# A change to a kernel

A Trainium2 kernel in Tile. Each change is traced through the code before it is run; then its result is given, and at the end why.

## The inputs

The reference program's inputs, by name, type and shape:

~~~text
x: float32 [128, 32, 256]
ctx_2048: float32 [128, 257, 256]
mask_Bx1xSxS_fk0: float32 [128, 1, 32, 32]
L0_xattn_q_w: float32 [256, 256]
L0_xattn_q_b: float32 [256]
L0_xattn_k_w: float32 [256, 256]
L0_xattn_k_b: float32 [256]
L0_xattn_v_w: float32 [256, 256]
L0_xattn_v_b: float32 [256]
L0_xattn_k_img_w: float32 [256, 256]
L0_xattn_k_img_b: float32 [256]
L0_xattn_v_img_w: float32 [256, 256]
L0_xattn_v_img_b: float32 [256]
L0_xattn_o_w: float32 [256, 256]
L0_xattn_o_b: float32 [256]
L0_xattn_norm_q_w: float32 [256]
L0_xattn_norm_k_w: float32 [256]
L0_xattn_norm_k_img_w: float32 [256]
L0_attn_wq: float32 [256, 256]
L0_attn_wk: float32 [256, 256]
L0_attn_wv: float32 [256, 256]
L0_attn_wout: float32 [256, 256]
L0_attn_lambda_q1: float32 [64]
L0_attn_lambda_q2: float32 [64]
L0_attn_lambda_k1: float32 [64]
L0_attn_lambda_k2: float32 [64]
L0_attn_subln_weight: float32 [128]
L0_ffn_weight1: bfloat16 [704, 256]
L0_ffn_weight2: bfloat16 [704, 256]
L0_ffn_weight3: bfloat16 [256, 704]
L1_xattn_Wq: float32 [256, 256]
L1_xattn_Wk: float32 [256, 256]
L1_xattn_Wv: float32 [256, 256]
L1_xattn_Wo: float32 [256, 256]
L1_xattn_gate: float32 [1, 32, 1, 1]
L1_attn_Wq: float32 [256, 256]
L1_attn_Wk: float32 [256, 256]
L1_attn_Wv: float32 [256, 256]
L1_attn_Wo: float32 [256, 256]
L1_ffn_Wg: float32 [8, 256, 256]
L1_ffn_Wu: float32 [8, 256, 256]
L1_ffn_Wd: float32 [8, 256, 256]
L1_ffn_Wr: float32 [256, 8]
L1_ffn_temperature: float32 [1]
~~~

## The kernel

This version passes the check below. Parts that the changes do not touch are left out, as marked.

~~~python
# ... lines 1 to 6 stand in the diff
from concourse import mybir
from concourse._compat import with_exitstack
F32 = mybir.dt.float32
F16 = mybir.dt.float16
BF = mybir.dt.bfloat16
AF = mybir.ActivationFunctionType
ALU = mybir.AluOpType
AX = mybir.AxisListType
PSUM = bass.MemoryType.PSUM
# ... lines 16 to 20 left out
HD = (16, 8)
VW = (528, 544)
WS = 64.0
# ... lines 24 to 27 left out
TICK, WARM = 4096 / 1.2, 3060.0
QB = 3
IWS = 1.0 / WS
# ... lines 31 to 39 stand in the diff
    def put(name, a):
        nonlocal n
        a = np.asarray(a, np.float32).reshape(128, -1)
        at[name] = (n, a.shape[1])
        cols.append(a)
        n += a.shape[1]
    put("ident", np.eye(128))
    put("m2", (p[:, None] // 16) % 2 == np.arange(2))
# ... lines 48 to 58 stand in the diff
    put("bcos", np.repeat(c, 2, axis=1) * np.float32(IWS))
    put("bsin", np.stack([-sn, sn], -1).reshape(128, 64) * np.float32(IWS))
    inv = 1.0 / 10000.0 ** (np.arange(0, 8, 2, dtype=np.float32) / 8)
    fr = np.outer(np.arange(32, dtype=np.float32), inv)
    c, sn = np.cos(fr).astype(np.float32)[pos], np.sin(fr).astype(np.float32)[pos]
    put("dcos", np.concatenate([c, c], 1) * np.float32(IWS))
# ... lines 65 to 71 stand in the diff
class Est:
    LAT = {"pe": 196.0, "act": 150.0, "dve": 135.0, "pool": 75.0, "dma": 910.0}
    def __init__(self):
        self.busy = {k: ([], []) for k in ("pe", "act", "dve", "pool", "hw", "dma")}
        self.w, self.r, self.free, self.slots, self.rec = {}, {}, {}, {}, []
        self.end = self.pe = 0.0
        self.pl = []
# ... lines 79 to 89 left out
    def fit(self, e, t, d):
        S, D = self.busy[e]
# ... lines 92 to 108 left out
        for S, D in self.busy.values():
# ... lines 110 to 113 left out
    def cost(e, op, outs, ins):
        def n(a):
            return math.prod(a.shape[1:])
        def half(a):
            return mybir.dt.size(a.dtype) == 2 and a.space != PSUM
        o = outs[0]
# ... lines 120 to 125 stand in the diff
            ps = ins[0].space == PSUM
            d = (50.0 if ps else 92.0) + (127.0 if ps else 93.0) * (len(ins) > 1) + 0.84 * m
            return d + 100.0 * (len(outs) > 1) + 112.0 * (o.shape[0] in (32, 64))
# ... lines 129 to 157 left out
        (ps, pn), fr = a.ap[0], a.ap[1:]
# ... lines 159 to 163 left out
        hi = lo + 1
# ... lines 165 to 208 left out
        fin, end = end, end + self.LAT[e]
# ... lines 210 to 214 left out
        for n, (p0, p1, lo, hi) in Wr:
# ... lines 216 to 220 left out
        self.end = max(self.end, end)
# ... lines 222 to 228 left out
            ap = [x for x in list(a) + [v for q, v in k.items() if q != "accum_out"] if hasattr(x, "tensor")]
# ... lines 230 to 239 left out
        self.cm, self.name, self.bufs, self.est = cm, name, bufs, est
# ... lines 241 to 246 left out
    def tile(self, shape, dt, name, tag=None, bufs=None):
        kw = {k: v for k, v in (("tag", tag), ("bufs", bufs)) if v is not None}
        t = self.p.tile(shape, dt, name=name, **kw)
        key, n = (self.name, tag or name), t.tensor.name
        self.names.append(n)
        self.est.free[n] = self.floor
        if q_last := self.est.slots.get(key, ([], 1))[0][-1:]:
            self.est.prev[n] = q_last[0]
        q, b = self.est.slots.setdefault(key, ([], bufs or self.bufs))
        if len(q) >= b:
            self.est.free[n] = max(self.floor, self.est.last(q[-b]))
        q.append(n)
        del q[:-b]
        self.est.rec.append(key)
        return t
class Stream:
    def __init__(self, name, fn, n, bias=0.0, pace=0.0):
        self.name, self.fn, self.n, self.bias, self.pace = name, fn, n, bias, pace
# ... lines 265 to 269 left out
        est.rec, est.end, est.pe = [], 0.0, 0.0
# ... lines 271 to 291 left out
class Body:
    def __init__(self, ctx, tc, T, out, NB, stages):
        self.ctx, self.tc, self.T, self.out = ctx, tc, T, out
        self.est = Est()
        self.nc = Core(tc.nc, self.est)
        self.taken, self.held = set(), set()
        self.NB, self.NH, self.stages = NB, NB // HB, stages
        self.xt, self.qst, self.ue, self.st = {}, {}, {}, {}
        self.done = {}
    def pool(self, name, bufs=1, space=None, side=None):
# ... lines 302 to 305 left out
    def cst(self, name):
        o, n = CAT[name]
        return self.const[:, o:o + n]
    def tk(self, hold=False):
        free = [b for b in self.banks if b.tensor.name not in self.taken and b.tensor.name not in self.held]
        b = min(free, key=lambda b: self.est.last(b.tensor.name))
        n = b.tensor.name
        self.est.fresh(n)
        (self.held if hold else self.taken).add(n)
        return b
    def tkh(self):
        return self.tk().bitcast(F16)
    def mask(self, out, src, col, eng):
        if eng == "act":
            self.nc.scalar.activation(out, src, AF.Copy, scale=col)
        else:
            self.nc.vector.tensor_scalar(out, src, col, None, ALU.mult)
    def need(self, *keys):
        while not all(k in self.done for k in keys):
            yield None
        yield (max([self.done[k] for k in keys] + [0.0]),)
    def mark(self, *key):
        self.done[key] = self.est.end
    def pipeline(self, streams):
# ... lines 330 to 332 left out
        while live:
            D = est.busy["pe"][1]
            T = D[-1] if D else 0.0
# ... lines 336 to 353 left out
    def split_ps(self, ps, hi, lo, scale=None):
        nc = self.nc
        if scale is None:
            nc.scalar.copy(hi, ps)
            nc.vector.tensor_tensor(lo, ps, hi, ALU.subtract)
        else:
            nc.scalar.activation(hi, ps, AF.Copy, scale=scale)
# ... lines 361 to 367 stand in the diff
        if name in self.W:
            hi, lo = self.W[name]
        else:
            hi = pool.tile([128, 2, C], F16, name=name + "h")
            lo = pool.tile([128, 2, C], F16, name=name + "l")
        for c0 in range(0, C, 128):
# ... lines 374 to 384 left out
            nc.scalar.activation(hi[:, :, c], s3, AF.Copy, scale=WS)
            nc.vector.scalar_tensor_tensor(lo[:, :, c], s3, WS, hi[:, :, c], ALU.mult, ALU.subtract)
            yield "now"
        self.W[name] = (hi, lo)
    def load_w(self, pool, name, C, bufs=None, stage=None):
        nc = self.nc
        hi = pool.tile([128, 2, C], F16, name=name + "h", bufs=bufs)
        lo = pool.tile([128, 2, C], F16, name=name + "l", bufs=bufs)
        d = self.T[name].rearrange("p k c -> p (k c)")
        hf, lf = hi.rearrange("p k c -> p (k c)"), lo.rearrange("p k c -> p (k c)")
        SW = 512 if stage else 256
        for c0 in range(0, 2 * C, SW):
            n = min(SW, 2 * C - c0)
            st = stage.tile([128, SW], F32, name="wst", tag="fhid", bufs=2) if stage else self.stp.tile([128, SW], F32, name="wst")
            nc.sync.dma_start(st[:, :n], d[:, c0:c0 + n])
            nc.scalar.activation(hf[:, c0:c0 + n], st[:, :n], AF.Copy, scale=WS)
            nc.vector.scalar_tensor_tensor(lf[:, c0:c0 + n], st[:, :n], WS, hf[:, c0:c0 + n], ALU.mult, ALU.subtract)
            yield "now"
        self.W[name] = (hi, lo)
    def mm_tok(self, ps, hT, tt, W, c0, N):
        nc = self.nc
        seq = [(a, b, k) for a, b in ((0, 0), (0, 1), (1, 0)) for k in (0, 1)]
        for i, (a, b, k) in enumerate(seq):
            nc.tensor.matmul(ps, hT[:, a, k, tt * 128:tt * 128 + 128], W[b][:, k, c0:c0 + N], start=(i == 0), stop=(i == len(seq) - 1))
    def mm_feat(self, ps, W, c0, M, xh, xl):
        nc = self.nc
        seq = [(b, x, k) for b, x in ((0, xh), (0, xl), (1, xh)) for k in (0, 1)]
        for i, (b, x, k) in enumerate(seq):
            nc.tensor.matmul(ps, W[b][:, k, c0:c0 + M], x(k), start=(i == 0), stop=(i == len(seq) - 1))
    def ln_T(self, xts, pool, tag=None):
        nc = self.nc
        n = len(xts)
        mv = self.sm.tile([128, 2, 2], F32, name="bmv")
        for t in range(n):
            st = self.sm.tile([128, 6], F32, name="bst")
            nc.vector.bn_stats(st, xts[t])
            nc.vector.bn_aggr(mv[:, t, :], st)
# ... lines 422 to 430 stand in the diff
        for t, h in enumerate(hs):
            for k in range(2):
                nc.tensor.transpose(ps[:, (k * n + t) * 128:(k * n + t) * 128 + 128], h[:, k * 128:k * 128 + 128], self.ident)
        hT = pool.tile([128, 2, 2, 128 * n], F16, name="hT")
        self.split_ps(ps[:, :256 * n], hT[:, 0].rearrange("p k t -> p (k t)"), hT[:, 1].rearrange("p k t -> p (k t)"))
        return hT
    def ln_raw(self, xt, pool):
        nc = self.nc
        ps = self.tk()
        for k in range(2):
            nc.tensor.transpose(ps[:, k * 128:k * 128 + 128], xt[:, k * 128:k * 128 + 128], self.ident)
        hT = pool.tile([128, 2, 2, 128], F16, name="hT")
        self.split_ps(ps[:, :256], hT[:, 0].rearrange("p k t -> p (k t)"), hT[:, 1].rearrange("p k t -> p (k t)"))
        mv = self.sm.tile([128, 2], F32, name="rmv")
# ... lines 445 to 447 left out
        rs = self.sm.tile([128, 1], F32, name="rrs")
        self.rsqrt(rs, mv[:, 1:2], 1e-5)
        return hT, rs
    def out_proj(self, av, al, W, xt, sc):
        nc = self.nc
        ps = self.tk()
        seq = [(a, b, k) for a, b in ((av, 0), (av, 1), (al, 0)) for k in (0, 1)]
        for i, (a, b, k) in enumerate(seq):
            nc.tensor.matmul(ps[:, :256], a(k), W[b][:, k, :], start=(i == 0), stop=(i == 5))
        nc.vector.scalar_tensor_tensor(xt, ps[:, :256], sc, xt, ALU.mult, ALU.add)
    def trans2(self, src, pool, name):
        nc = self.nc
        ps = self.tk()
        for k in range(2):
            nc.tensor.transpose(ps[:, k * 128:k * 128 + 128], src[:, k * 128:k * 128 + 128], self.ident)
        o = pool.tile([128, 2, 2, 128], F16, name=name, tag="hT")
        self.split_ps(ps[:, :256], o[:, 0].rearrange("p k t -> p (k t)"), o[:, 1].rearrange("p k t -> p (k t)"))
        return o
    def setup(self):
        nc, ctx, T, NB, NH = self.nc, self.ctx, self.T, self.NB, self.NH
        self.cp = ctx.enter_context(self.pool("cp"))
        self.dr = ctx.enter_context(self.pool("dr", space=DRAM))
        self.drw = ctx.enter_context(self.pool("drw", 2, space=DRAM))
        self.W = {}
# ... lines 472 to 477 stand in the diff
        nc.vector.memset(self.mean, 1.0 / 256)
        self.nhalf = self.cp.tile([128, 8], F32, name="nhalf")
# ... lines 480 to 487 left out
        self.vd = [[self.dr.tile([8, 128, VW[i]], F16, name=f"vd{i}_{h}") for h in range(NH)] for i in range(2)]
    def setup_ctx(self):
        nc, T = self.nc, self.T
# ... lines 491 to 498 left out
    def k0_in(self, xh, xl, n):
        nc = self.nc
        kb = self.cx.tile([128, 2, 512], F32, name="kb", bufs=1)
        sq = self.cx.tile([128, 512], F32, name="sq", bufs=1)
# ... lines 503 to 539 left out
    def load_stack(self, dst, src, order=(0, 1, 0)):
# ... lines 541 to 543 left out
        nc, NB = self.nc, self.NB
# ... lines 545 to 566 left out
        ps = [self.tk() for _ in range(2)]
        seq = [(x, b, k) for x, b in ((ch, 0), (ch, 1), (cl, 0)) for k in (0, 1)]
# ... lines 569 to 597 left out
        ps = self.tk()
        seq = [(x, b, k) for x, b in ((ch, 0), (ch, 1), (cl, 0)) for k in (0, 1)]
# ... lines 600 to 615 left out
        h, c0 = n // 2, n % 2 * 512
# ... lines 617 to 646 left out
    def setup_vv(self):
        self.vvi = 0
        self.vv = [[self.cx.tile([128, VW[i]], F16, name=f"vv{i}_{j}", bufs=1) for j in range(3)] for i in range(2)]
# ... lines 650 to 656 stand in the diff
        nc, T = self.nc, self.T
        yield from self.load_wc(self.w0, "wa_q", 256)
        yield from self.load_w(self.w0, "wa_o", 256)
        def bc(name, src, pool=self.w0, tag=None):
# ... lines 661 to 665 left out
        self.wqk_bc = bc("wqk_bc", T["nqw"])
# ... lines 667 to 677 left out
        ps = self.tk()
# ... lines 679 to 682 left out
    def A_prep(self, h):
        nc, T = self.nc, self.T
        yield from self.need(("set", "A"), *[("pv", 2 * h - 3)] * (h > 1), *[("out", 0, h - NX)] * (h >= NX))
        xt = self.xp.tile([128, 256], F32, name="xt")
        self.xt[h] = xt
        nc.sync.dma_start(xt, T["x"][h])
        yield "end"
        hT, rs = self.ln_raw(xt, self.ap)
        yield [hT, rs]
        nc.gpsimd.tensor_tensor(xt, xt, self.ob_bc, ALU.add)
        ps = self.tk()
# ... lines 694 to 715 stand in the diff
        self.load_stack(Qst.rearrange("p j b c -> p j (b c)"), lambda hl: e2d[hl], (0, 0, 1))
        self.qst[h] = (Qst, e4)
        yield "end"
        self.mark("prep", h)
    def load_k(self, u):
        nc = self.nc
        layer, h = divmod(u, self.NH)
        for p in range(2):
            yield from self.need(("kv", h), *[("row", u - 1, p)] * (u > 0))
            khf = self.mk.tile([128, 2, 512], F16, name="khf")
# ... lines 726 to 729 left out
    def load_v(self, n):
# ... lines 731 to 737 left out
        V = self.mv.tile([128, 4, 544], F16, name="V")[:, :, :VW[layer]]
        nc.sync.dma_start(V, self.vd[layer][h][p * 4:p * 4 + 4].rearrange("c p n -> p c n"))
        self.V[n] = V
# ... lines 741 to 746 left out
        nb = 64 // HD[layer]
# ... lines 748 to 752 left out
        pl = self.mn.tile([128, 4, 8], F32, name="pl", bufs=3).rearrange("p b a -> p (b a)")[:, :4 * nb].rearrange("p (b a) -> p b a", b=4)
# ... lines 754 to 803 left out
        nb = 64 // HD[layer]
# ... lines 805 to 807 left out
        self.uc[u] = Uc
# ... lines 809 to 832 left out
        nb = 64 // d
        yield [Ps[1][1]]
        po = self.tk()
# ... lines 836 to 848 left out
        for hh in range(4):
# ... lines 850 to 855 left out
    def attn_fin(self, u):
# ... lines 857 to 859 left out
        Uc, pl = self.uc.pop(u), self.st.pop(u)
        gate = self.tg if layer else None
        ue = self.ue.pop(h).rearrange("p b a d -> p (b a d)") if layer else None
        W = self.W[("wa_o", "wd_o")[layer]]
        VL = self.mn.tile([128, 256], F32, name="VL")
        nc.sync.dma_start(VL, self.vld[layer][:, h * 4:h * 4 + 4, :].rearrange("a b f -> a (b f)").unsqueeze(1).to_broadcast([4, 32, 256]))
        d = HD[layer]
# ... lines 867 to 876 stand in the diff
        def f(x):
            return x.rearrange("p b a -> p (b a)").unsqueeze(2).to_broadcast(sh)
        nc.gpsimd.tensor_tensor(t3, VL.rearrange("p (a d) -> p a d", d=d), f(pl), ALU.mult)
# ... lines 880 to 885 left out
        ps = self.tk()
        for bp in range(2):
            nc.tensor.transpose(ps[:, bp * 128:bp * 128 + 128], Tm[:, bp * 128:bp * 128 + 128], self.ident)
        aT = self.mn.tile([128, 2, 128], F32, name="aT", tag="Tm")
        for b2 in range(2):
            for hp in range(2):
                src = ps[64 * b2:64 * b2 + 64, :256].rearrange("p (bp kk hp q) -> p hp bp kk q", bp=2, kk=2, hp=2)[:, hp]
                dst = aT[64 * hp:64 * hp + 64].rearrange("p kk (bp b2 q) -> p b2 bp kk q", bp=2, b2=2)[:, b2]
                nc.scalar.copy(dst, src)
        av = aT.rearrange("p k t -> p (k t)").bitcast(BF)[:, 1::2]
# ... lines 896 to 902 stand in the diff
        P = self.pp.tile([128, 512], F32, name="P")
        nc.scalar.activation(P, ps, AF.Exp, scale=scale)
# ... lines 905 to 908 left out
    def setup_B(self):
        nc, T = self.nc, self.T
# ... lines 911 to 919 left out
        self.nlam = self.w0.tile([128, 1], F32, name="nlam")
# ... lines 921 to 927 left out
    def rope(self, ps, hd, cos, sin, outp, name, rs=None):
# ... lines 929 to 955 left out
    def B_gen(self, h):
        nc = self.nc
        yield from self.need(("att", h), ("set", "B"))
        xt = self.xt[h]
        hT, rs = self.ln_raw(xt, self.bw)
        yield [hT, rs]
        ps = self.tk()
# ... lines 963 to 965 left out
        ps = self.tk()
# ... lines 967 to 970 left out
        ps = self.tk()
        for k in range(4):
            nc.tensor.transpose(ps[:, k * 128:k * 128 + 128], qk[:, k * 128:k * 128 + 128], self.ident)
        qkT = self.bw.tile([128, 2, 4, 128], F16, name="qkT")
        self.split_ps(ps, qkT[:, 0].rearrange("p k t -> p (k t)"), qkT[:, 1].rearrange("p k t -> p (k t)"))
# ... lines 976 to 1006 stand in the diff
        ps = self.tk()
        for H in range(2):
            for i, (a, b) in enumerate(((0, 0), (0, 1), (1, 0))):
# ... lines 1010 to 1012 left out
        for H in range(2):
            nc.scalar.activation(jk, ps[:, H * 128:H * 128 + 128], AF.Square, scale=IWS / math.sqrt(128.0), accum_out=ss[:, H:H + 1])
        self.rsqrt(ss, ss, 1e-5)
        on = self.bw.tile([128, 256], F32, name="on")
        for H in range(2):
# ... lines 1018 to 1021 left out
        self.out_proj(lambda k: oT[:, 0, k, :], lambda k: oT[:, 1, k, :], self.W["wb_o"], xt, IWS)
        self.mark("B", h)
        yield "end"
# ... lines 1025 to 1032 stand in the diff
        w3d = self.dr.tile([88 * 2048], BF, name="w3d")
        ones = self.nf.tile([88, 88], F32, name="nfones")
        nc.vector.memset(ones, 1.0)
        for wi in range(3):
# ... lines 1037 to 1045 left out
            mb = self.nf.tile([88, 1], BF, name="nfmb")
# ... lines 1047 to 1103 left out
        xts = [self.xt[2 * g], self.xt[2 * g + 1]]
        hT = yield from self.ln_T(xts, self.cw, "glu_t")
        yield "end"
        hid = self.cw.tile([128, 6, 256], F32, name="hid")
        hl = self.cw.tile([128, 6, 256], F16, name="hidl")
# ... lines 1109 to 1131 left out
        nc, T = self.nc, self.T
# ... lines 1133 to 1141 left out
        nc, T = self.nc, self.T
        u = self.NH + h - NX
        yield from self.need(("swap", 1), ("prep", self.NH - 1), ("out", 0, h), *[("pv", 2 * (self.NH + h - QB) + 1)] * (h >= QB), *[("ue", h - 2), ("row", self.NH + h - 2, 1)] * (h > 1), *[("out", *divmod(u, self.NH))] * (u >= 0))
        xt = self.xp.tile([128, 256], F32, name="xt")
# ... lines 1146 to 1148 left out
        hT, rs = self.ln_raw(xt, self.dw)
        yield [hT, rs]
        yield from self.need(("cen",), *[("Ds", h - 1)] * (h > 0))
        ps = self.tk()
# ... lines 1153 to 1155 left out
        ps = self.tk()
# ... lines 1157 to 1160 left out
        ps = self.tk()
        for k in range(4):
            nc.tensor.transpose(ps[:, k * 128:k * 128 + 128], qk[:, k * 128:k * 128 + 128], self.ident)
        qkT = self.dw.tile([128, 2, 4, 128], F16, name="qkT")
# ... lines 1165 to 1170 left out
        mk = self.dw.tile([128, 4, 32], F32, name="mk")
# ... lines 1172 to 1174 left out
        for hl in range(2):
# ... lines 1176 to 1181 left out
        for hl, e in enumerate((eh, el)):
# ... lines 1183 to 1189 left out
        self.d2[h] = (Qst, KstS, mk)
        self.mark("prep", self.NH + h)
    def D_self(self, h):
        nc = self.nc
        yield from self.need(("prep", self.NH + h), *[("att", self.NH + h - 2)] * (h > 1))
        Qst, KstS, mk = self.d2.pop(h)
        SCL = float(np.float32(1.0 / math.sqrt(8)))
        S = self.dw.tile([128, 8, 4, 32], F32, name="dS")
# ... lines 1198 to 1210 left out
        Sf = S.rearrange("p a b k -> p (a b) k")
        mx = self.sm.tile([128, 32], F32, name="s32")
        mb = mx.unsqueeze(2).to_broadcast([128, 32, 32])
# ... lines 1214 to 1217 left out
        ue = self.mq1.tile([128, 4, 8, 8], F32, name="ue")
        rs = self.sm.tile([128, 4, 8], F32, name="s32", tag="s32")
        for q2 in range(2):
# ... lines 1221 to 1223 left out
            PT = self.dw.tile([128, 2, 4, 128], F16, name="dPT")
# ... lines 1225 to 1232 left out
            for q in range(4):
                qd = q2 * 4 + q
                for i, (a, d) in enumerate(((0, 0), (0, 1), (1, 0))):
# ... lines 1236 to 1243 stand in the diff
                self.mark("ue", h)
            yield "pe"
    def setup_E(self):
# ... lines 1247 to 1249 left out
    def E_gen(self, h):
        nc = self.nc
        yield from self.need(("att", self.NH + h), ("set", "E"))
# ... lines 1253 to 1259 stand in the diff
        qa = self.ew.tile([128, 16, 2, 16], F16, name="qa")
        pq = ps[:, 0:256].rearrange("p (j d) -> p j d", j=16)
        pk = ps[:, 256:512].rearrange("p (j d) -> p j d", j=16)
# ... lines 1263 to 1268 left out
        ps = self.tk()
        self.mm_tok(ps[:, :256], hT, 0, self.W["we"], 512, 256)
        va = self.ew.tile([128, 16, 2, 16], F16, name="va", tag="hT")
# ... lines 1272 to 1359 stand in the diff
    def setup_F(self):
        nc, T = self.nc, self.T
        yield from self.need(("swap", 2))
        yield from self.load_w(self.w2, "wr", 8)
        for e in range(8):
# ... lines 1365 to 1373 left out
        ps = self.tk()
# ... lines 1375 to 1385 left out
        nc.scalar.activation(inh, z, AF.Exp, scale=-1.0)
        nc.vector.tensor_scalar(inh, inh, 1.0, None, ALU.add)
        nc.vector.reciprocal(inh, inh)
        lo = float(np.float32(0.5 - np.log(4.0 / 3.0)))
# ... lines 1390 to 1396 left out
        nc.scalar.activation(w, di, AF.Exp, scale=-10.0)
        nc.vector.tensor_tensor(w, w, zn, ALU.mult)
        fb = t("fb")
        nc.scalar.activation(fb, di, AF.Exp, scale=-1.0 / 0.3)
# ... lines 1401 to 1440 left out
        xts = [self.xt[self.NH + 2 * g], self.xt[self.NH + 2 * g + 1]]
        hT = yield from self.ln_T(xts, self.fw, "glu_t")
# ... lines 1443 to 1464 left out
        hid, hl, w = self.fh.pop(n)
        xts = [self.xt[self.NH + 2 * g], self.xt[self.NH + 2 * g + 1]]
# ... lines 1467 to 1483 left out
        def f(u):
            yield from fn()
            self.mark("set", name)
        return f
    def store(self, fn, span, layer, dst):
        def f(u):
            yield from fn(u)
            for h in range(u * span, u * span + span):
                self.nc.sync.dma_start(dst(h), self.xt.pop(layer * self.NH + h))
                self.mark("out", layer, h)
# ... lines 1494 to 1507 left out
        self.nc.vector.tensor_copy(self.ones4, self.cst("m4e"))
        self.mark("swap", 1)
    def swap_left(self, u):
# ... lines 1511 to 1513 left out
        def E(q):
# ... lines 1515 to 1517 left out
        self.ew = E(self.pool("ew"))
# ... lines 1519 to 1521 left out
    def build(self):
        ctx, NH, st = self.ctx, self.NH, self.stages
        E = ctx.enter_context
# ... lines 1525 to 1528 left out
        self.sm = E(self.pool("sm", 3))
        self.xp = E(self.pool("xp", NX))
        self.mn = E(self.pool("mn", 1))
        self.mk = E(self.pool("mk", 2))
# ... lines 1533 to 1539 stand in the diff
        self.cx = E(self.pool("cx", 2, side="right"))
        self.nf = E(self.pool("nf", side="right"))
        E = self.left.enter_context
# ... lines 1543 to 1545 left out
        self.bw = E(self.pool("bw"))
# ... lines 1547 to 1549 left out
        two = "D" in st
        NU = 2 * NH if two else NH
        seq = [("cld", self.ctx_load, 2 * NH), ("ctx", self.ctx_gen, 2 * NH), ("ldk", self.load_k, NU), ("ldv", self.load_v, 2 * NU), ("A_prep", self.A_prep, NH)]
# ... lines 1553 to 1555 left out
        sets = {"K0": lambda: self.left_k(0), "ctx": self.setup_ctx, "A": self.setup_A, "B": self.setup_B, "C": self.setup_C}
        if two:
            sets.update({"K1": lambda: self.left_k(1), "D": self.setup_D})
# ... lines 1559 to 1565 stand in the diff
        self.pipeline([Stream("set" + n, self.set(n, f), 1, BIAS.get("set" + n, 0.0)) for n, f in sets.items()]
                      + [Stream("left", lambda u: self.left_gen(), 1)]
                      + [Stream(n, f, k, BIAS.get(n, 0.0), PACE.get(n, 0.0)) for n, f, k in seq])
@with_exitstack
def tile_perceiver(ctx, tc, T, out, NB, stages="ABCDEF"):
    Body(ctx, tc, T, out, NB, stages).build()
def head_order(w, d):
# ... lines 1573 to 1591 stand in the diff
    a["wk0"] = lhs(f(g0 + "k_img_w").T)
    a["wv0"], a["wv1"] = lhs(f(g0 + "v_img_w").T), lhs(f(g1 + "Wv"))
    a["wd_qk"] = lhs(cat(f(g1 + "Wq"), f(g1 + "Wk")))
    a["wa_q"], a["wa_o"] = lhs(f(g0 + "q_w").T), lhs(head_order(f(g0 + "o_w").T, 16))
    a["wb"] = lhs(cat(f(ga + "wq").T, f(ga + "wk").T, f(ga + "wv").T))
    a["wb_o"] = lhs(f(ga + "wout").T)
    a["wd_o"] = lhs(head_order(f(g1 + "Wo"), 8))
    a["we"] = lhs(cat(f(gb + "Wq").T, f(gb + "Wk").T, f(gb + "Wv").T))
    a["we_o"] = lhs(f(gb + "Wo").T)
    a["wr"] = lhs(f(gf + "Wr"))
    for e in range(8):
        a[f"wg{e}"], a[f"wu{e}"], a[f"wdn{e}"] = (lhs(f(gf + n)[e]) for n in ("Wg", "Wu", "Wd"))
    a["temp"] = f(gf + "temperature").reshape(1)
    a["kb"] = np.ascontiguousarray(f(g0 + "k_img_b").reshape(2, 128).T)
# ... lines 1606 to 1615 left out
def make(nc, arrays, NB, stages="ABCDEF"):
    T = {n: nc.dram_tensor("in_" + n, v.shape, mybir.dt.from_np(v.dtype), kind="ExternalInput").ap() for n, v in arrays.items()}
# ... lines 1618 to 1620 left out
def kernel(**inputs):
    import concourse.bacc as bacc
    from concourse.bass_utils import run_bass_kernel_spmd
    NB = 128
    arrays = layout(inputs, NB)
    nc = bacc.Bacc("TRN2", target_bir_lowering=False, num_devices=1)
# ... lines 1627 to 1630 stand in the diff
~~~

## The check

Each version is built for the chip and then run in the instruction-level simulator with its race detector on. The run must end, and the outputs must be finite and agree with the reference within bounds. A version can fail by a data race, a semaphore race, a deadlock, NaN or inf, wrong values, a read of memory that it has not written, or a refusal by the build. The simulator fills memory that was never written with NaN and refuses most reads of bytes that still belong to an earlier tile. Tile gives a tile its slot at its first write; tiles of one tag take their slots in the order in which the code first writes them, while other ready work may be reordered; a deadlock over slots is found when the kernel is built. The race detector takes semaphore waits and drains, with what follows from them, as order. Queue order serves between TensorE's matmuls and transposes, except in the row-tile case below; on another engine it does not order a compute instruction's write after an earlier compute instruction's read, whatever the distance. It also counts as data races, when nothing orders them, two engines on one PSUM bank and 32-partition quadrant, reads included; two matmuls from different row tiles of one tiling mode into one bank and quadrant; and two Pool instructions in which different Q7 cores both read or both write the same 16 partitions, the cores being counted from each operand's start partition. A wait on an engine's compute instruction covers its earlier compute instructions. Most reads of SBUF or PSUM bytes last written under another tensor's name are refused, padding included.

## Change 1, to the kernel above

~~~diff
--- before.py
+++ after.py
@@ -1,6 +1,7 @@
 import bisect
 import math
 from contextlib import ExitStack
+import ml_dtypes
 import numpy as np
 import concourse.bass as bass
 import concourse.tile as tile
@@ -31,9 +32,6 @@
 NEG = -1.0e30
 NF4 = [-1.0, -0.6953125, -0.5234375, -0.39453125, -0.28515625, -0.1845703125, -0.09130859375, 0.0,
        0.07958984375, 0.1611328125, 0.24609375, 0.337890625, 0.44140625, 0.5625, 0.72265625, 1.0]
-def row_order():
-    r = np.arange(32)
-    return 2 * (r % 16) + r // 16
 def const_table():
     p = np.arange(128)
     cols, at, n = [], {}, 0
@@ -48,11 +46,7 @@
     put("m4a", (p[:, None] // 16) % 4 == np.arange(4))
     put("m4d", (p[:, None] // 8) % 4 == np.arange(4))
     put("m4e", p[:, None] // 32 == np.arange(4))
-    put("bmask", np.where(p[:, None] // 32 == p[None] // 32, 0.0, NEG))
-    i = p % 32
-    s = (i % 2) * 16 + i // 2
-    put("cmask", np.where(np.arange(32)[None] <= s[:, None], 0.0, NEG))
-    pos = row_order()[p % 32]
+    pos = p % 32
     inv = 1.0 / 10000.0 ** (np.arange(0, 64, 2)[:32].astype(np.float64) / 64)
     ang = np.outer(np.arange(32), inv)
     c, sn = np.cos(ang).astype(np.float32)[pos], np.sin(ang).astype(np.float32)[pos]
@@ -65,7 +59,14 @@
     put("dsin", np.concatenate([-sn, sn], 1) * np.float32(IWS))
     put("iota8", np.broadcast_to(8.0 - np.arange(8), (128, 8)))
     return np.concatenate(cols, 1), at
+def mask_table():
+    p = np.arange(128)
+    s = p % 32
+    b = np.where(p[:, None] // 32 == p[None] // 32, 0.0, NEG)
+    c = np.where(np.arange(32)[None] <= s[:, None], 0.0, NEG)
+    return np.concatenate([np.eye(128), b, c], 1).astype(ml_dtypes.bfloat16)
 CONST, CAT = const_table()
+MASKS = mask_table()
 THR = [-0.84375, -0.60546875, -0.45703125, -0.337890625, -0.234375, -0.1376953125, -0.04541015625, 0.0400390625,
        0.12060546875, 0.2041015625, 0.29296875, 0.390625, 0.50390625, 0.64453125, 0.86328125]
 FT = [128] * 5 + [64]
@@ -120,6 +121,8 @@
         if e == "pe":
             if op == "transpose":
                 return max(25.0, n(o) / 2.4 * (2 if mybir.dt.size(ins[0].dtype) == 4 else 1))
+            if ins[0].shape[0] in (32, 64):
+                return max(12.0, n(ins[1]) / 2.4 * ins[0].shape[0] / 128)
             return 426.0 if mybir.dt.size(ins[0].dtype) == 4 else max(25.0, n(ins[1]) / 2.4 + 1.0)
         m = max([n(o)] + [n(a) for a in ins])
         if e == "act":
@@ -361,7 +364,10 @@
             nc.vector.scalar_tensor_tensor(lo, ps, scale, hi, ALU.mult, ALU.subtract)
     def rsqrt(self, o, a, eps):
         w, n = a.shape[0], a.shape[-1]
-        self.nc.vector.tensor_scalar(o, a, eps, None, ALU.add)
+        if a.space != PSUM:
+            self.nc.scalar.activation(o, a, AF.Copy, bias=eps)
+        else:
+            self.nc.vector.tensor_scalar(o, a, eps, None, ALU.add)
         self.nc.gpsimd.tensor_tensor(o, o, self.nhalf[:w, :n], ALU.pow)
     def load_wc(self, pool, name, C, stage=None):
         nc = self.nc
@@ -422,9 +428,11 @@
         rs = self.sm.tile([128, 2], F32, name="brs")
         self.rsqrt(rs[:, :n], mv[:, :n, 1], 1e-5)
         hs = []
+        nm = self.sm.tile([128, 2], F32, name="bnm")
         for t in range(n):
+            nc.gpsimd.tensor_scalar(nm[:, t:t + 1], mv[:, t, 0:1], rs[:, t:t + 1], -1.0, ALU.mult, ALU.mult)
             h = pool.tile([128, 256], F32, name=f"lnh{t}", tag=tag, bufs=tag and n)
-            nc.vector.tensor_scalar(h, xts[t], mv[:, t, 0:1], rs[:, t:t + 1], ALU.subtract, ALU.mult)
+            nc.scalar.activation(h, xts[t], AF.Identity, bias=nm[:, t:t + 1], scale=rs[:, t:t + 1])
             hs.append(h)
         yield "end"
         ps = self.tk()
@@ -472,6 +480,9 @@
         self.const = self.cp.tile(list(CONST.shape), F32, name="const")
         nc.sync.dma_start(self.const, T["const"])
         self.ident = self.cst("ident")
+        mk = self.cp.tile(list(MASKS.shape), BF, name="masks")
+        nc.sync.dma_start(mk, T["masks"])
+        self.identb, self.bmask, self.cmask = mk[:, :128], mk[:, 128:256], mk[:, 256:288]
         self.identh = self.cp.tile([128, 128], F16, name="identh")
         nc.vector.tensor_copy(self.identh, self.ident)
         self.mean = self.cp.tile([128, 128], F32, name="mean")
@@ -650,7 +661,7 @@
         for i in range(2):
             d = HD[i]
             for t in self.vv[i]:
-                self.nc.vector.memset(t.rearrange("p (b c) -> p b c", c=2 * d + 1)[:, :, 2 * d:], WS)
+                self.nc.vector.memset(t.rearrange("p (b c) -> p b c", c=2 * d + 1)[:, :, 2 * d:], 1.0)
         self.cxt = {}
         self.done[("set", "vv")] = 0.0
     def setup_A(self):
@@ -694,22 +705,23 @@
         self.mm_tok(ps[:, :256], hT, 0, self.W["wa_q"], 0, 256)
         qf = self.ap.tile([128, 256], F32, name="qf")
         nc.vector.scalar_tensor_tensor(qf, ps[:, :256], rs, self.qb_bc, ALU.mult, ALU.add)
+        qn = self.ap.tile([128, 256], F32, name="qn")
+        nc.gpsimd.tensor_tensor(qn, qf, self.wqk_bc, ALU.mult)
         jk = self.ap.tile([128, 256], BF, name="jk", tag="hT")
         sq = self.sm.tile([128, 1], F32, name="ssq")
         nc.scalar.activation(jk, qf, AF.Square, scale=IWS / 16, accum_out=sq)
         self.rsqrt(sq, sq, 1e-6)
         yield "end"
-        qn = self.ap.tile([128, 256], F32, name="qn")
-        nc.vector.scalar_tensor_tensor(qn, qf, sq, self.wqk_bc, ALU.mult, ALU.mult)
+        nc.scalar.activation(qn, qn, AF.Copy, scale=sq)
         yield "end"
         qT = self.trans2(qn, self.ap, "qT")
         e4 = self.mq0.tile([128, 2, 4, 4, 32], F16, name="eh")
         e2 = self.ap.tile([128, 2, 2, 4, 2, 32], F16, name="e2")
         q4 = qT.rearrange("p h k (b q) -> p (h k) b q", b=4)
         for i in range(4):
-            self.mask(e4[:, :, :, i, :], q4[:, 0:2], self.cst("m4a")[:, i:i + 1], "dve")
+            self.mask(e4[:, :, :, i, :], q4[:, 0:2], self.cst("m4a")[:, i:i + 1], "act")
         for i in range(2):
-            self.mask(e2[:, :, :, :, i, :].rearrange("p h k b q -> p (h k) b q"), q4, self.cst("m2")[:, i:i + 1], "dve")
+            self.mask(e2[:, :, :, :, i, :].rearrange("p h k b q -> p (h k) b q"), q4, self.cst("m2")[:, i:i + 1], "act")
         e2d = self.drw.tile([2, 2, 128, 256], F16, name="e2d")
         nc.sync.dma_start(e2d.rearrange("h k p c -> p h k c"), e2.rearrange("p h k b i q -> p h k (b i q)"))
         Qst = self.mq0.tile([97, 8, 4, 64], F16, name="QstA")
@@ -867,10 +879,10 @@
         nb = 64 // d
         U = Uc.rearrange("p b (a c) -> p b a c", c=17)
         s = self.sm.tile([128, 32], F32, name="aos")[:, :4 * nb].rearrange("p (b a) -> p b a", b=4)
-        nc.vector.scalar_tensor_tensor(s, pl, WS, U[:, :, :, 16], ALU.mult, ALU.add)
+        nc.gpsimd.tensor_tensor(s, pl, U[:, :, :, 16], ALU.add)
         nc.vector.reciprocal(s, s)
         if gate is not None:
-            nc.vector.tensor_tensor(s, s, gate.unsqueeze(1).to_broadcast([128, 4, nb]), ALU.mult)
+            nc.gpsimd.tensor_tensor(s, s, gate.unsqueeze(1).to_broadcast([128, 4, nb]), ALU.mult)
         Tm = self.mn.tile([128, 256], F32, name="Tm")
         sh = [128, 4 * nb, d]
         t3 = Tm.rearrange("p (a d) -> p a d", d=d)
@@ -896,7 +908,7 @@
         al = self.mn.tile([128, 256], F16, name="aTl")
         nc.gpsimd.tensor_tensor(al, aT.rearrange("p k t -> p (k t)"), av, ALU.subtract)
         yield "end"
-        self.out_proj(lambda k: av[:, k * 128:k * 128 + 128], lambda k: al[:, k * 128:k * 128 + 128], W, self.xt[u], IWS)
+        self.out_proj(lambda k: av[:, k * 128:k * 128 + 128], lambda k: al[:, k * 128:k * 128 + 128], W, self.xt[u], IWS * IWS)
         self.mark("att", u)
     def expP(self, ps, scale):
         nc = self.nc
@@ -976,31 +988,32 @@
         yield "end"
         ps = [self.tk() for _ in range(2)]
         for H in range(2):
+            for j in range(2):
+                nc.tensor.matmul(ps[j][:, H * 128:H * 128 + 128], self.identb, self.bmask, start=True, stop=False)
             for i, (a, b) in enumerate(((0, 0), (0, 1), (1, 0))):
                 for j in range(2):
                     r = slice(64 * j, 64 * j + 64)
-                    nc.tensor.matmul(ps[j][:, H * 128:H * 128 + 128], qkT[r, a, H, :], qkT[r, b, 2 + H, :], start=(i == 0), stop=(i == 2))
+                    nc.tensor.matmul(ps[j][:, H * 128:H * 128 + 128], qkT[r, a, H, :], qkT[r, b, 2 + H, :], start=False, stop=(i == 2))
         sc = float(np.float32(1.0) / np.float32(128 ** -0.5))
-        S = self.bw.tile([128, 4, 128], F32, name="bS", tag="rbt2")
-        for j in range(2):
-            nc.vector.tensor_tensor(S[:, j::2], ps[j][:, :256].rearrange("p (h k) -> p h k", h=2), self.cst("bmask").unsqueeze(1).to_broadcast([128, 2, 128]), ALU.add)
-        yield "end"
-        mx = self.sm.tile([128, 4], F32, name="bmx")
-        nc.vector.tensor_reduce(mx, S, AX.X, ALU.max)
-        nc.vector.tensor_scalar(mx, mx, -sc, None, ALU.mult)
-        sm_ = self.sm.tile([128, 4], F32, name="bsm")
-        for i in range(4):
-            nc.scalar.activation(S[:, i], S[:, i], AF.Exp, bias=mx[:, i:i + 1], scale=sc, accum_out=sm_[:, i:i + 1])
-        nc.vector.reciprocal(sm_, sm_)
-        s2 = sm_.rearrange("p (h two) -> p h two", two=2)[:, :, 1]
-        nc.vector.tensor_scalar(s2, s2, self.nlam, None, ALU.mult)
+        S = self.bw.tile([128, 2, 128], F32, name="bS", tag="rbt2")
+        mx = self.sm.tile([128, 2, 2], F32, name="bmx")
+        sm_ = self.sm.tile([128, 2, 2], F32, name="bsm")
+        for j in (1, 0):
+            p3 = ps[j][:, :256].rearrange("p (h k) -> p h k", h=2)
+            nc.vector.tensor_reduce(mx[:, j], p3, AX.X, ALU.max)
+            nc.gpsimd.tensor_scalar(mx[:, j], mx[:, j], -sc, None, ALU.mult)
+            for H in range(2):
+                nc.scalar.activation(S[:, H] if j else p3[:, H], p3[:, H], AF.Exp, bias=mx[:, j, H:H + 1], scale=sc, accum_out=sm_[:, j, H:H + 1])
+            nc.vector.reciprocal(sm_[:, j], sm_[:, j])
+        nc.gpsimd.tensor_scalar(sm_[:, 1], sm_[:, 1], self.nlam, None, ALU.mult)
         for H in range(2):
-            nc.vector.tensor_scalar(S[:, 2 * H], S[:, 2 * H], sm_[:, 2 * H:2 * H + 1], None, ALU.mult)
-            nc.vector.scalar_tensor_tensor(S[:, 2 * H], S[:, 2 * H + 1], sm_[:, 2 * H + 1:2 * H + 2], S[:, 2 * H], ALU.mult, ALU.add)
+            o = ps[0][:, H * 128:H * 128 + 128]
+            nc.vector.tensor_scalar(o, o, sm_[:, 0, H:H + 1], None, ALU.mult)
+            nc.vector.scalar_tensor_tensor(S[:, H], S[:, H], sm_[:, 1, H:H + 1], o, ALU.mult, ALU.add)
         yield "end"
         ps = self.tk()
         for H in range(2):
-            nc.tensor.transpose(ps[:, H * 128:H * 128 + 128], S[:, 2 * H], self.ident)
+            nc.tensor.transpose(ps[:, H * 128:H * 128 + 128], S[:, H], self.ident)
         PT = self.bw.tile([128, 2, 2, 128], F16, name="bPT")
         self.split_ps(ps[:, :256], PT[:, 0].rearrange("p h t -> p (h t)"), PT[:, 1].rearrange("p h t -> p (h t)"))
         yield "end"
@@ -1025,8 +1038,6 @@
     def setup_C(self):
         nc, T = self.nc, self.T
         yield from self.need(("set", "A"))
-        self.identb = self.nf.tile([128, 128], BF, name="identb")
-        nc.vector.tensor_copy(self.identb, self.ident)
         w1T = [self.w0.tile([128, 2, 704], BF, name=f"ffn{i}") for i in range(2)]
         self.w12T = w1T
         self.w3T = self.w0.tile([128, 6, 256], BF, name="ffn3")
@@ -1236,8 +1247,8 @@
                     nc.tensor.matmul(ps[:, q * 128:q * 128 + 128], PT[:, a, q, :], self.Vd[:, d, qd].rearrange("p b c -> p (b c)"), start=(i == 0), stop=(i == 2))
             for hh in range(4):
                 p = slice(32 * hh, 32 * hh + 32)
-                nc.scalar.activation(ue[p, :, q2 * 4:q2 * 4 + 4].rearrange("p b a d -> p a b d"),
-                                     ps[p].rearrange("p (a b hh d) -> p hh a b d", a=4, b=4, hh=4)[:, hh], AF.Copy, scale=IWS)
+                nc.scalar.copy(ue[p, :, q2 * 4:q2 * 4 + 4].rearrange("p b a d -> p a b d"),
+                               ps[p].rearrange("p (a b hh d) -> p hh a b d", a=4, b=4, hh=4)[:, hh])
             if q2:
                 nc.gpsimd.tensor_tensor(ue, ue, rs.unsqueeze(3).to_broadcast([128, 4, 8, 8]), ALU.mult)
                 self.ue[h] = ue
@@ -1253,7 +1264,7 @@
         xt = self.xt[self.NH + h]
         hT, rs = self.ln_raw(xt, self.ew)
         rq = self.sm.tile([128, 1], F32, name="rrq")
-        nc.vector.tensor_scalar(rq, rs, IWS, None, ALU.mult)
+        nc.scalar.activation(rq, rs, AF.Copy, scale=IWS)
         yield [hT, rq]
         ps = self.tk()
         self.mm_tok(ps, hT, 0, self.W["we"], 0, 512)
@@ -1272,88 +1283,73 @@
         self.split_ps(ps[:, 0:256].rearrange("p (j d) -> p j d", j=16), va[:, :, 0, :], va[:, :, 1, :], rs)
         vd = self.drw.tile([128, 512], F16, name="evd")
         nc.sync.dma_start(vd, va.rearrange("p j a d -> p (j a d)"))
-        yield from self.need(*[("Eq", h - 2)] * (h > 1))
+        yield from self.need(*[("Ev", h - 2)] * (h > 1))
         VE = self.ew.tile([128, 4, 4, 32], F16, name="VE", bufs=2)
-        src = vd.rearrange("(b p hq hm) (j c) -> p hm j hq b c", b=4, p=2, hq=4, j=16)
-        for p in range(2):
-            for hq in range(4):
-                nc.sync.dma_start(VE[64 * p:64 * p + 64, hq], src[p, :, :, hq].rearrange("hm j b c -> (hm j) b c"))
-        yield from self.need(*[("Es", h - 1)] * (h > 0))
+        src = vd.rearrange("(bh hm p) (j c) -> hm (p j) bh c", hm=4, p=2, j=16)
+        for m in range(4):
+            nc.sync.dma_start(VE[32 * m:32 * m + 32].rearrange("q b hq c -> q (b hq) c"), src[m])
+        yield from self.need(*[("Es", h - 2)] * (h > 1))
         tr = []
         for i, t in enumerate((qa, kb[0], kb[1])):
-            o = self.ew.tile([128, 512], F16, name=f"tr{i}", tag=None if i else "hT")
-            nc.vector.transpose(o, t.rearrange("p j a d -> p (j a d)"))
+            o = self.ew.tile([128, 512], F16, name=f"tr{i}", bufs=2)
+            nc.vector.transpose(o.rearrange("c (r j) -> c j r", j=16), t.rearrange("p j a d -> p j (a d)"))
             tr.append(o)
-        Qb = self.ew.tile([128, 4, 512], F16, name="Qb")
-        for i in range(4):
-            self.mask(Qb[:, i], tr[0], self.cst("m4e")[:, i:i + 1], "act")
-        self.e1[h] = (Qb, tr, VE)
+        self.e1[h] = (tr, VE)
         self.mark("E1", h)
-    def E_mask(self, h):
-        nc = self.nc
-        yield from self.need(("E1", h), *[("E", h - 1)] * (h > 0))
-        Qb, tr, VE = self.e1.pop(h)
-        yield [VE]
-        Vb = self.ew.tile([128, 2, 4, 4, 4, 16], F16, name="Vb")
-        for hl in range(2):
-            for i in range(4):
-                self.mask(Vb[:, hl, :, :, i, :].rearrange("p a b d -> p (a b) d"),
-                          VE.rearrange("p a b (h d) -> p (a b) h d", h=2)[:, :, hl, :], self.cst("m4a")[:, i:i + 1], "act")
-        self.e2[h] = (Qb, tr, Vb)
-        self.mark("Eq", h)
     def E_att(self, h):
         nc = self.nc
-        yield from self.need(("Eq", h))
+        yield from self.need(("E1", h))
         xt = self.xt[self.NH + h]
-        Qb, tr, Vb = self.e2.pop(h)
-        ps = self.tk()
-        Qv = Qb.rearrange("p b (i h) -> p h b i", h=16)
-        pv = ps.rearrange("s (q p m j) -> s q m p j", q=4, p=2, m=4)
+        tr, VE = self.e1.pop(h)
+        ps = self.tk()
+        p3 = ps.rearrange("s (h c) -> s h c", h=16)
+        nc.tensor.matmul(p3, self.identb, self.cmask.unsqueeze(1).to_broadcast([128, 16, 32]), start=True, stop=False)
+        tv = [t.rearrange("c (h s) -> c h s", h=16) for t in tr]
         for hd in range(16):
             for i in range(2):
-                kv = tr[1 + i].rearrange("c (j p h) -> c h p j", p=2, h=16)[:, hd]
-                nc.tensor.matmul(pv[:, hd // 4, hd % 4], Qv[:, hd], kv, start=(i == 0), stop=(i == 1))
-        S = self.ew.tile([128, 4, 2, 4, 16], F32, name="eS")
-        Sv = S.rearrange("s q p m j -> s q m p j")
-        cm = self.cst("cmask").rearrange("s (p j) -> s p j", p=2)
+                for b in range(4):
+                    r = slice(32 * b, 32 * b + 32)
+                    nc.tensor.matmul(p3[r, hd], tv[0][r, hd], tv[1 + i][r, hd],
+                                     start=False, stop=(hd == 15 and i == 1))
         self.mark("Es", h)
-        for q in range(4):
-            nc.vector.tensor_tensor(S[:, q], ps[:, q * 128:q * 128 + 128].rearrange("s (p m j) -> s p m j", p=2, m=4), cm.unsqueeze(2).to_broadcast([128, 2, 4, 16]), ALU.add)
-        yield "end"
+        S = self.ew.tile([128, 16, 32], F32, name="eS")
         mx = self.sm.tile([128, 16], F32, name="emx")
-        mxv = mx.rearrange("s (q m) -> s q m", m=4)
-        def per(op):
-            for q in range(4):
-                mb = mxv[:, q].unsqueeze(1).unsqueeze(3).to_broadcast([128, 2, 4, 16])
-                (nc.vector if op == ALU.subtract else nc.gpsimd).tensor_tensor(S[:, q], S[:, q], mb, op)
-        nc.vector.tensor_reduce(mxv, Sv, AX.XY, ALU.max)
-        per(ALU.subtract)
-        Sf = S.rearrange("s q p m j -> s (q p m j)")
-        nc.scalar.activation(Sf, Sf, AF.Exp, scale=1.0 / 16)
-        nc.vector.tensor_reduce(mxv, Sv, AX.XY, ALU.add)
+        mb = mx.unsqueeze(2).to_broadcast([128, 16, 32])
+        nc.vector.tensor_reduce(mx, p3, AX.X, ALU.max)
+        nc.vector.tensor_tensor(S, p3, mb, ALU.subtract)
+        nc.scalar.activation(S, S, AF.Exp, scale=1.0 / 16)
+        nc.vector.tensor_reduce(mx, S, AX.X, ALU.add)
         nc.vector.reciprocal(mx, mx)
-        per(ALU.mult)
-        yield "end"
-        ps = self.tk()
+        nc.gpsimd.tensor_tensor(S, S, mb, ALU.mult)
+        yield "end"
+        ps = self.tk()
+        Sf = S.rearrange("s h c -> s (h c)")
         for hq in range(4):
-            nc.tensor.transpose(ps[:, hq * 128:hq * 128 + 128], S[:, hq].rearrange("s p m j -> s (p m j)"), self.ident)
+            nc.tensor.transpose(ps[:, hq * 128:hq * 128 + 128], Sf[:, hq * 128:hq * 128 + 128], self.ident)
         PT = self.ew.tile([128, 2, 4, 128], F16, name="ePT")
         self.split_ps(ps, PT[:, 0].rearrange("p h t -> p (h t)"), PT[:, 1].rearrange("p h t -> p (h t)"))
-        yield "end"
+        yield [VE, PT]
         po = self.tk(True)
-        for b in range(4):
-            for hq in range(4):
-                o = po[64 * (hq % 2):64 * (hq % 2) + 64, (hq // 2) * 128 + b * 32:(hq // 2) * 128 + b * 32 + 32]
-                for i, (a, d) in enumerate(((0, 0), (0, 1), (1, 0))):
-                    nc.tensor.matmul(o, Vb[:, d, hq, b].rearrange("p h d -> p (h d)"), PT[:, a, hq, b * 32:b * 32 + 32], start=(i == 0), stop=(i == 2))
+        for hq in range(4):
+            for i, (a, d) in enumerate(((0, 0), (0, 1), (1, 0))):
+                for t in range(4):
+                    for m in range(4):
+                        b = (m + t) % 4
+                        c = (hq * 4 + m) * 16
+                        r = slice(32 * m, 32 * m + 32)
+                        nc.tensor.matmul(po[32 * b:32 * b + 32, c:c + 16], PT[r, a, hq, 32 * b:32 * b + 32], VE[r, b, hq, 16 * d:16 * d + 16],
+                                         start=(i == 0), stop=(i == 2))
             yield "pe"
-        aT = self.ew.tile([128, 2, 2, 128], F16, name="aTE", tag="eS")
+        self.mark("Ev", h)
+        eo = self.ew.tile([128, 256], F32, name="eo", tag="eS")
+        nc.scalar.copy(eo, po[:, :256])
+        self.held.remove(po.tensor.name)
+        yield "end"
+        ps = self.tk()
         for k in range(2):
-            pv = po[:, k * 128:k * 128 + 128].rearrange("p (b j2 r) -> p b r j2", b=4, j2=8)
-            hi = aT[:, 0, k, 0:128].rearrange("p (b r j2) -> p b r j2", b=4, r=4)
-            lo = aT[:, 1, k, 0:128].rearrange("p (b r j2) -> p b r j2", b=4, r=4)
-            self.split_ps(pv, hi, lo)
-        self.held.remove(po.tensor.name)
+            nc.tensor.transpose(ps[:, k * 128:k * 128 + 128], eo[:, k * 128:k * 128 + 128], self.ident)
+        aT = self.ew.tile([128, 2, 2, 128], F16, name="aTE")
+        self.split_ps(ps[:, :256], aT[:, 0].rearrange("p k t -> p (k t)"), aT[:, 1].rearrange("p k t -> p (k t)"))
         yield "end"
         self.out_proj(lambda k: aT[:, 0, k, :], lambda k: aT[:, 1, k, :], self.W["we_o"], xt, IWS * IWS)
         self.mark("E", h)
@@ -1533,7 +1529,7 @@
         self.mv = E(self.pool("mv", 2))
         self.pp = E(self.pool("pp", 4))
         self.stp = E(self.pool("stp", 1))
-        self.khf, self.V, self.uc, self.d2, self.e2, self.e1, self.fh = {}, {}, {}, {}, {}, {}, {}
+        self.khf, self.V, self.uc, self.d2, self.e1, self.fh = {}, {}, {}, {}, {}, {}
         self.KstL = [None, None]
         self.right, self.left = E(ExitStack()), E(ExitStack())
         E = self.right.enter_context
@@ -1559,7 +1555,7 @@
             last, fn = seq[-1][0], seq[-1][1]
             seq[-1] = ("C", self.store(self.C_gen, 2, 0, lambda h: self.xd[h]), NH // 2)
             sets.update({"E": self.setup_E, "F": self.setup_F})
-            seq += [("E", self.E_gen, NH), ("Em", self.E_mask, NH), ("Eatt", self.E_att, NH), ("F", self.F_gen, NH // 2), ("Fd", self.F_down, NH * 4)]
+            seq += [("E", self.E_gen, NH), ("Eatt", self.E_att, NH), ("F", self.F_gen, NH // 2), ("Fd", self.F_down, NH * 4)]
         else:
             n, fn, k = seq[-1]
             seq[-1] = (n, self.store(fn, NH // k, 0, lambda h: self.out[h]), k)
@@ -1573,19 +1569,18 @@
     return np.ascontiguousarray(w.reshape(64 // d, 4, d, -1).transpose(1, 0, 2, 3)).reshape(w.shape)
 def layout(i, NB=128):
     f = lambda n: np.asarray(i[n])
-    ro = row_order()
     NH = NB // HB
     def lhs(w):
         w = np.asarray(w)
         return np.ascontiguousarray(w.reshape(2, 128, -1).transpose(1, 0, 2))
-    a = {"const": CONST}
-    x = f("x")[:NB][:, ro]
+    a = {"const": CONST, "masks": MASKS}
+    x = f("x")[:NB]
     a["x"] = np.ascontiguousarray(x.reshape(NH, 128, 256))
     cT = f("ctx_2048")[:NB].transpose(2, 0, 1)
     m = cT[:, :, :256].reshape(2, 128, NH * 2, 512)
     a["ctxm"] = np.ascontiguousarray(m.transpose(2, 1, 0, 3))
     a["ctxl"] = np.ascontiguousarray(cT[:, :, 256].reshape(2, 128, NB).transpose(1, 0, 2))
-    mk = f("mask_Bx1xSxS_fk0")[:NB, 0][:, ro][:, :, ro]
+    mk = f("mask_Bx1xSxS_fk0")[:NB, 0]
     a["mask"] = np.ascontiguousarray(mk.reshape(NB // 4, 4, 32, 32).transpose(0, 2, 1, 3))
     cat = lambda *w: np.concatenate(w, axis=1)
     g0, g1, ga, gb, gf = "L0_xattn_", "L1_xattn_", "L0_attn_", "L1_attn_", "L1_ffn_"
@@ -1627,4 +1622,4 @@
     make(nc, arrays, NB)
     r = run_bass_kernel_spmd(nc, [{"in_" + n: v for n, v in arrays.items()}], core_ids=[0])
     o = np.asarray(r.results[0]["out_0_dram"]).reshape(NB, 32, 256)
-    return np.ascontiguousarray(o[:, np.argsort(row_order())])
+    return o
~~~

### Trace

1. Hunks in order.
 - `ml_dtypes` import. `row_order` is removed. `bmask` and `cmask` leave CONST, and `pos = p % 32`.
 - New `mask_table`/`MASKS`: bf16, [128, 288].
 - Est cost for 32- or 64-row matmuls.
 - `rsqrt`: the add moves to ScalarE for a non-PSUM source.
 - `ln_T`: new tile `bnm`; normalisation on ScalarE.
 - `setup`: tile `masks` in `cp`, views `identb`, `bmask`, `cmask`.
 - `setup_vv`: memset 1.0 in place of WS.
 - `A_prep`: `qn` made on Pool, then scaled on ScalarE; masks on "act".
 - `attn_fin`: the sum and the gate move to Pool; out_proj scale becomes IWS*IWS.
 - `B_gen`: mask by matmul into `ps[j]`; softmax partly in PSUM; `bS` halves.
 - `setup_C`: its own `identb` is removed.
 - `D_self`: `ue` is copied without IWS.
 - E: `rq` on ScalarE, new `VE` layout, `tr` with 2 buffers, `Qb`/`Vb`/`E_mask` removed, score and value matmuls on 32-row tiles, tile `eo`.
 - `build` loses `e2` and the "Em" stream. `layout` and `kernel` lose the row permutation.

2. Masks. `mk` is written by `nc.sync.dma_start(mk, T["masks"])`, and `make` gives each array a bf16 DRAM tensor. The columns are eye 0..127, b 128..255 and c 256..287, matching `mk[:, :128]`, `mk[:, 128:256]`, `mk[:, 256:288]`. All 288 are written before any reader. `identb` keeps its name for C's users. -1e30 is finite in bf16. Closed.

3. `rsqrt` and `ln_T`. `nc.scalar.activation(o, a, AF.Copy, bias=eps)` computes a + eps; `nhalf` is 8 wide and n is at most 4. In `ln_T`, `nm = mv * rs * -1`, then `Identity` gives rs·x − mean·rs, which equals (x − mean)·rs. The Pool operands are all SBUF. Closed.

4. Scale bookkeeping in `attn_fin`. Before: s = WS·pl + U16 with U16 = WS·sum, so Tm came out unscaled from WS-scaled U and VL, and out_proj used IWS. Now U16 = sum and s = pl + sum, so Tm is WS times larger, and out_proj removes it with `IWS * IWS`. For layer 1, `ue` also keeps WS, since `AF.Copy, scale=IWS` became `copy`. These agree in all three terms on the printed lines.

5. `A_prep`. Old: (qf·sq)·wqk. New: qf·wqk on Pool, then times `sq` on ScalarE. Same product. `qn` is first written before `jk`; its tag is its own name. Closed.

6. `B_gen`. For H=0, `start=True` writes the mask to ps[j] columns 0..127, then three K=64 matmuls add with `start=False`. Then H=1's `start=True` clears the bits of the whole bank. Does that harm H=0? Its last matmul (i=2) has already been issued, so no later add depends on its bits. The row tiles j=0 and j=1 go to separate banks ps[0] and ps[1]. The mask matmul uses all 128 rows, another tiling mode.

7. B softmax. With j=1 Exp goes to S, with j=0 into PSUM as fp32. `scalar_tensor_tensor(S[:, H], S[:, H], ..., o, ...)` has one PSUM tensor input, o; `tensor_scalar(o, o, ...)` likewise. Pool touches only `mx`, `sm_` and `nlam`, in SBUF. `sm_[:, 1]` is complete before Pool scales it by `nlam`. Closed.

8. VE. `src` is "(bh hm p) (j c) -> hm (p j) bh c": 16·4·2 = 128 rows; p steps 512 and j 32·16 = 512 in all, so (p j) merges to 32 partitions. bh = 4b + hq matches "q (b hq) c". The partition is the first destination dim. Four DMAs, m = 0..3, cover 128 partitions.

9. Score matmuls. `tr` holds index r·16+j, so "(h s)" gives h = r//2 and s = (r%2)·16+j. The mask matmul starts the bank, 512 columns on all four quadrants. Then b uses rows 32b and writes `p3[r, hd]`, partitions 32b. Row tile 0 writes quadrant 0, row tile 3 quadrant 3; for hd=0, 7 and 15 the pairing is the same. No two row tiles meet in one quadrant, and `start=False` adds on bits set by the mask. Closed by `p3[r, hd], tv[0][r, hd]` sharing r.

10. Waits. `E_gen` waits for ("Ev", h-2) before VE (2 buffers) and ("Es", h-2) before `tr` (2 buffers). `E_att` waits for ("E1", h) and marks "Es", "Ev" and "E" itself. `E_mask`, the marker of "Eq", goes together with the printed waits on it. No cycle appears among these.

11. Value matmuls. For each hq and i, t and m run 0..3 with `b = (m + t) % 4`; the operands are `PT[r, a, hq, ...]` with r = 32m, and the output is `po[32 * b:32 * b + 32, c:c + 16]`. By hand at hq=0, i=0:
 - t=0: row tiles 0,1,2,3 to quadrants 0,1,2,3.
 - t=1: row tiles 0,1,2,3 to quadrants 1,2,3,0.
 - t=3: row tiles 0,1,2,3 to quadrants 3,0,1,2.
 Quadrant 1 is written by row tile 1 at columns 16..31, then three instructions later by row tile 0 at columns 0..15. All of `po` is one bank. Does disjointness of columns save it? The Trainium skill's PSUM page states that two TensorE writes from different row tiles of one tiling mode into one bank and quadrant collide, and the check counts the pair by bank and quadrant.

12. Is there an order between that pair? Nothing but TensorE work lies inside the t and m loops; `yield "pe"` comes only after the 48 matmuls of one hq and is a scheduling point of the generator, not a wait. Tile gives two TensorE instructions queue order only, and the check says queue order does not serve across row tiles. The rotation by t makes the four matmuls of one round disjoint, but round t+1 revisits each quadrant from another row tile. The same happens at hq=3, i=2. The pair stays unordered on every schedule.

13. Accumulation there. At i=0 every matmul has `start=True`. In quadrant 0 the order is m=0 (t=0), m=3 (t=1), m=2 (t=2), m=1 (t=3). By the Trainium skill's PSUM page, each start clears the written-bits over the bank and quadrant, so after i=0 only m=1's columns 16..31 of this hq have bits set. At i=1, `start=False` for m=0, 2 and 3 overwrites the hi·hi product with the small hi·lo term, instead of adding. Three heads of four lose their main value: finite but wrong output.

14. Remaining E lines. `eo` takes tag "eS" after S's last reads, the transposes. `po` is fully written, columns 0..255 on four quadrants, before `nc.scalar.copy(eo, po[:, :256])`. `aTE` now has its own tag and is written by `split_ps`. `layout` and `kernel` drop the row order on input, mask and output alike.

15. Weighing. Two faults sit in the value matmuls of `E_att`, both certain. The row-tile collision of steps 11 and 12 arises at the first hq and is reported by the race detector as the run goes. The forecast is a data race on one PSUM bank and quadrant, with wrong values behind it.

Verdict before the run: it fails with a data race (chance of passing: 4 in 100).

### Result

The version failed with a data race.

~~~text
PsumBankConflict: PSUM bank conflict (core 0): PE WRITE(bank0_58) and the earlier PE WRITE(bank0_58) both use PSUM bank 0, partitions 32-63, and nothing orders them: the earlier instruction is PE instruction #33352 and engine PE is only synchronized with PE instructions through #33294. PSUM collision: two Tensor Engine matmuls from different row tiles (stationary operands at SBUF partitions 32 and 0, tiling mode 32x32) write the same PSUM bank quadrant (partitions 32-63 and 32-63) without ordering. The PE array runs different row tiles of one tiling mode concurrently; on trn2 this is NRT error 1004 (PSUM_COLLISION) at 4 or more fp32 columns per matmul and silently wrong sums at 1-2 columns.
Prior Instruction I-30524 :  PE Matmult wait:S[DMAHW3_49]>=3440 out=[dt.float32@bank0_58_set+16400:[[512, 32], [1, 16]]] in=[dt.float16@VE_29984_set+16512:[[512, 32], [1, 16]], dt.float16@ePT_30453_set+32800:[[1024, 32], [1, 32]]] start_tensor_calc=True stop_tensor_calc=False tile_size=(32, 32) tile_position=(32, 32) ldweights=False 
Current Instruction I-30527 :  PE Matmult out=[dt.float32@bank0_58_set+16384:[[512, 32], [1, 16]]] in=[dt.float16@VE_29984_set+128:[[512, 32], [1, 16]], dt.float16@ePT_30453_set+32:[[1024, 32], [1, 32]]] start_tensor_calc=True stop_tensor_calc=False tile_size=(32, 32) tile_position=(0, 32) ldweights=False 
~~~

## Trying a fix

Steps 11 to 13 found this. The message's I-30524, stationary at partition 32, and I-30527, at partition 0, are m=1 at t=0 and m=0 at t=1, both on bank 0, partitions 32-63. One row tile per bank visit removes the collision and the interleaved starts.

~~~diff
--- before.py
+++ after.py
@@ -1330,20 +1330,19 @@
         self.split_ps(ps, PT[:, 0].rearrange("p h t -> p (h t)"), PT[:, 1].rearrange("p h t -> p (h t)"))
         yield [VE, PT]
-        po = self.tk(True)
-        for hq in range(4):
-            for i, (a, d) in enumerate(((0, 0), (0, 1), (1, 0))):
-                for t in range(4):
-                    for m in range(4):
-                        b = (m + t) % 4
-                        c = (hq * 4 + m) * 16
-                        r = slice(32 * m, 32 * m + 32)
+        eo = self.ew.tile([128, 256], F32, name="eo", tag="eS")
+        ev = eo.rearrange("p (hq m d) -> p m hq d", hq=4, m=4)
+        for m in range(4):
+            po = self.tk()
+            r = slice(32 * m, 32 * m + 32)
+            for hq in range(4):
+                c = hq * 16
+                for i, (a, d) in enumerate(((0, 0), (0, 1), (1, 0))):
+                    for b in range(4):
                         nc.tensor.matmul(po[32 * b:32 * b + 32, c:c + 16], PT[r, a, hq, 32 * b:32 * b + 32], VE[r, b, hq, 16 * d:16 * d + 16],
                                          start=(i == 0), stop=(i == 2))
-            yield "pe"
-        self.mark("Ev", h)
-        eo = self.ew.tile([128, 256], F32, name="eo", tag="eS")
-        nc.scalar.copy(eo, po[:, :256])
-        self.held.remove(po.tensor.name)
-        yield "end"
+            nc.scalar.copy(ev[:, m], po[:, :64].rearrange("p (hq d) -> p hq d", hq=4))
+            if m == 3:
+                self.mark("Ev", h)
+            yield "end" if m == 3 else "pe"
         ps = self.tk()
         for k in range(2):
~~~

Each visit to a bank now uses one row tile, and the ScalarE copy empties it before reuse, so a wait separates row tiles that meet in a bank. Each quadrant finishes its three terms before the next start. Four copies of 64 columns fill all 256 columns of `eo`. No bank is held across a yield and no SBUF tile is added. The left-out scheduler and later stages, not reached by the failed run, carry the remaining risk. Chance of passing: 85 in 100.

The patched version passed the check.

The run confirms that the value matmuls of `E_att` no longer race and that the outputs agree within bounds; the patched version was not run on a chip. The patch cures the fault: a row tile's matmuls end in a copy before their bank is reused. It gives up the rotation `b = (m + t) % 4` over row tiles within one bank, and one copy of 256 columns becomes four of 64.

## Why change 1 failed

The deciding rule stands in the check and the message, and the Trainium skill's PSUM page agrees: row tiles of one tiling mode must not write one bank and quadrant without synchronisation, disjoint columns included.

The value matmuls before the change used all-128-row operands (`Vb[:, d, hq, b]`, `PT[:, a, hq, ...]`), so they had one row tile.

A chip would be harmed: at 16 fp32 columns per matmul the PSUM page gives error 1004, measured for at least 4 columns.

The trace in hindsight. Steps 11 and 12 decided it: the first named the pair of writes, the second showed that nothing orders it, and the message confirms both.

Step 2 is wrong in one clause: `make` does not give each array a bf16 DRAM tensor, since `mybir.dt.from_np(v.dtype)` gives each array its own dtype, which is bf16 for `masks`; its conclusion stands.

Step 4 rests partly on left-out lines between the t3 product and the transposes.

Step 13's second fault, a later `start=True` clearing the bits of three of four heads in a quadrant, holds by the PSUM page but no run showed it, since the detector stopped first. The patched version lacks it: in each bank and quadrant the three terms of one hq are followed through on the same columns before the next start.

To carry over. When matmuls are cut into 32- or 64-row tiles, list for each output bank and quadrant which stationary row tiles of one tiling mode write it, over all loop trips. Two different ones need a wait or an explicit drain between them; here the copy out of the bank gives the wait, and disjoint columns do not separate them. Check as well whether a `start=True` falls inside another open group of that bank and quadrant.
